# A change to a kernel

A Trainium2 kernel in raw Bass. Each change is traced through the code before it is run; then its result is given, and at the end why.

## The inputs

From the reference program:

~~~python
kernel_name = 'mk_lm_tower_d1_tok_ids768_r4_d7879d'
~~~

The reference program's inputs, by name, type and shape:

~~~text
x: int32 [8, 256]
L0_tok_emb_table: float32 [50257, 64]
L0_tok_spos0: float32 [3, 64]
L0_tok_spos1: float32 [3, 64]
L0_attn_gamma_in: float32 [192]
L0_attn_beta_in: float32 [192]
L0_attn_W_in: float32 [192, 768]
L0_attn_conv_w: float32 [384, 3]
L0_attn_conv_b: float32 [384]
L0_attn_x_proj_w: float32 [2, 384, 44]
L0_attn_dt_w: float32 [2, 12, 384]
L0_attn_dt_b: float32 [2, 384]
L0_attn_A_log: float32 [2, 384, 16]
L0_attn_D_skip: float32 [2, 384]
L0_attn_merge_w: float32 [2]
L0_attn_gamma_out: float32 [384]
L0_attn_beta_out: float32 [384]
L0_attn_W_out: float32 [384, 192]
L0_ffn_router_w: float32 [8, 192]
L0_ffn_probe_w: float32 [24, 192]
L0_ffn_router_emb: float32 [8, 24]
L0_ffn_fatigue: float32 [8]
L0_ffn_energy: float32 [8]
L0_ffn_w_fast1: float32 [8, 192, 768]
L0_ffn_w_slow1: float32 [8, 192, 768]
L0_ffn_h_fast1: float32 [8, 192, 768]
L0_ffn_m_gate1: float32 [8]
L0_ffn_b1: float32 [8, 768]
L0_ffn_w_fast2: float32 [8, 768, 192]
L0_ffn_w_slow2: float32 [8, 768, 192]
L0_ffn_h_fast2: float32 [8, 768, 192]
L0_ffn_m_gate2: float32 [8]
L0_ffn_b2: float32 [8, 192]
~~~

## The kernel

This version passes the check below. Parts that the changes do not touch are left out, as marked.

~~~python
import concourse.bass as bass
from concourse import mybir
from contextlib import ExitStack
FP32 = mybir.dt.float32
BF16 = mybir.dt.bfloat16
I32 = mybir.dt.int32
U32 = mybir.dt.uint32
ALU = mybir.AluOpType
ACT = mybir.ActivationFunctionType
AX = mybir.AxisListType
P = 128
BATCH, SEQ = 8, 256
TOK = BATCH * SEQ
TILES = TOK // P
SUB = 64
NPOS = 3
C = 192
KT, KC = 2, C // 2
DI = 384
DB = DI // P
NS = 16
RANK = 12
GT = 512
NG = TOK // GT
TG = GT // P
SG = GT // SEQ
PAIR = 2
UG = 2 * (NS // PAIR)
NU = NG * UG
IG = UG * DB
ITEMS = NG * IG
E, H = 8, 768
HB = H // P
HT = TILES // 2
STATES, C_BUFS = 4, 3
SP = 3
DR = 24
RC = E + DR + 1 + E
EPS = 1e-5
CH_CONV, CH_CB, CH_DTB, CH_ALOG, CH_D = 0, 3, 4, 6, 38
CH = 40
SHIFT = P.bit_length() - 1
TOP = 2
RAWS = 3
SLOTS = (TOP * TOK - E) // P + E
BATCHES = (0, 2, 8, 16, 24, 32, SLOTS)
HH = H // 2
GATE_W = 2 * TG * DI
class Steps:
    def __init__(self, eng, sem, base=0):
        self.eng, self.sem, self.base, self.n = eng, sem, base, 0
    def __call__(self, ins):
        ins.then_inc(self.sem, 1)
        self.n += 1
    def wait(self):
        self.eng.wait_ge(self.sem, self.base + self.n)
    def then(self, ins):
        self(ins)
        self.wait()
def build(nc, tok, emb, spos, pos, chan, w_in, gb_in, xproj, dt_w, gb_out, w_out, merge, w_route, emb_t,
          energy, fatigue, gates12, b1, b2, wf1, ws1, hf1, wf2, ws2, hf2, gates_dram, b_rows, x_rows, y_rows, out):
    ctx = ExitStack()
    with ctx:
        def sb(name, shape, dt=FP32):
            return ctx.enter_context(nc.sbuf_tensor(name, shape, dt))
        def sem(name):
            return ctx.enter_context(nc.semaphore(name))
        tok_sb = sb("tok_sb", [P, TILES], I32)
        ident = sb("ident", [P, P])
        chan_sb = sb("chan_sb", [P, DB, CH])
        neg_a = sb("neg_a", [P, DB, 2, NS])
        d_merged = sb("d_merged", [P, DB])
        skip = sb("skip", [P, DB, P])
        gb_in_sb = sb("gb_in_sb", [KC, KT, 2])
        merge_sb = sb("merge_sb", [P, 2])
        row_scale = sb("row_scale", [P, 1])
        w_route_sb = sb("w_route_sb", [KC, KT, RC])
        emb_t_sb = sb("emb_t_sb", [DR, E])
        energy_sb = sb("energy_sb", [P, E])
        fatigue_sb = sb("fatigue_sb", [P, E])
        mg_sb = sb("mg_sb", [P, 2, E])
        b2_sb = sb("b2_sb", [E, C])
        eps_sb = sb("eps_sb", [P, 1])
        zeros = sb("zeros", [P, PAIR, SG])
        ones = sb("ones", [P, P])
        iota_e = sb("iota_e", [P, E])
        iota_i = sb("iota_i", [P, E], I32)
        iota_p = sb("iota_p", [P, P])
        iota_pi = sb("iota_pi", [P, P], I32)
        before = sb("before", [P, P])
        row_ii = sb("row_ii", [P, TOP, TILES], I32)
        row_lo_i = sb("row_lo_i", [P, TOP, TILES], I32)
        row_lo = sb("row_lo", [P, TOP, TILES])
        row_id = sb("row_id", [P, TOP, TILES])
        row_hi = sb("row_hi", [P, TOP, TILES])
        spare = sb("spare", [P, SLOTS])
        spare_i = sb("spare_i", [P, SLOTS], I32)
        ln_in = sb("ln_in", [P, TILES, C])
        ln_flat = ln_in[:].rearrange("p a b -> p (a b)")
        resid = sb("resid", [P, TILES, C])
        stats = sb("stats", [P, TILES, 6])
        mv = sb("mv", [P, TILES, 2])
        rs = sb("rs", [P, TILES])
        mv2 = sb("mv2", [P, TILES, 2])
        rs2 = sb("rs2", [P, TILES])
        nt1 = sb("nt1", [P, TILES])
        nt2 = sb("nt2", [P, TILES])
        gain = sb("gain", [P, E])
        gain_r = sb("gain_r", [P, E])
        gain_p = sb("gain_p", [P, E])
        gain_1 = sb("gain_1", [P, E])
        bias_e = sb("bias_e", [P, E])
        emb_sq = sb("emb_sq", [DR, E])
        y_sum = sb("y_sum", [P, TILES])
        y_neg = sb("y_neg", [P, TILES])
        y_sq = sb("y_sq", [P, TILES])
        ARENA = 44032
        arena = sb("arena", [P, ARENA])
        used = [0]
        def cut(shape, dt=FP32, parts=P):
            n = 1
            for s in shape:
                n *= s
            words = n if dt != BF16 else n // 2
            assert used[0] + words <= ARENA, used[0]
            v = arena[0:parts, used[0]:used[0] + words]
            used[0] += words
            if dt != FP32:
                v = v.bitcast(dt)
            if len(shape) == 2:
                v = v.rearrange("p (a b) -> p a b", b=shape[1])
            if len(shape) == 3:
                v = v.rearrange("p (a b c) -> p a b c", b=shape[1], c=shape[2])
            if len(shape) == 4:
                v = v.rearrange("p (a b c d) -> p a b c d", b=shape[1], c=shape[2], d=shape[3])
            return v
        u_all = [cut([DB, GT]) for _ in range(NG)]
        y_all = [m.rearrange("p a b -> p (a b)").rearrange("p (t d) -> p t d", d=DI) for m in u_all]
        temps = used[0]
        dt_all = [[cut([DB, GT]) for _ in range(2)] for _ in range(NG)]
        bt = cut([TILES, 2 * NS])
        fronts = used[0]
        c_bc = [None] + [cut([PAIR, GT]) for _ in range(C_BUFS - 1)]
        decay = [[cut([PAIR, GT]) for _ in range(DB)] for _ in range(2)]
        state = [cut([PAIR, GT]) for _ in range(STATES)]
        ODD = P + 1
        xt_flat = [cut([PAIR * TG * DI + DB * (ODD - P)]) for _ in range(2)]
        dtu_t = [[ln_flat[:, TG * DI * d:TG * DI * (d + 1)].rearrange("p (t c) -> p t c", t=TG) for d in range(2)],
                 [cut([TG, DI]) for _ in range(2)]]
        def xt(i, n, t, blk=None):
            at, step = DI * (TG * n + t), ODD if (n, t) == (PAIR - 1, TG - 1) else P
            if blk is not None:
                return xt_flat[i][:, at + step * blk:at + step * blk + P]
            return xt_flat[i][:, at:at + DB * step].rearrange("p (b c) -> p b c", b=DB)[:, :, 0:P]
        dtu = cut([DB, GT])
        c_bc[0] = cut([PAIR, GT])
        scan_end = used[0]
        dtu_at = scan_end - PAIR * GT - DB * GT
        used[0] = temps
        conv = [cut([DB, GT]) for _ in range(2)]
        sz = [cut([TG, DI]) for _ in range(2)]
        gate_in = [cut([2, TG, DI]) for _ in range(2)]
        used[0] = fronts
        w_in_sb = cut([KT, 2 * DI], parts=KC)
        pos_sb = cut([2, C])
        spos_sb = cut([2, NPOS, SUB])
        w_probe = cut([C], parts=DR)
        w_x = cut([DB, P])
        dt_w_sb = cut([DI], parts=64)
        gb_out_sb = cut([2, DI])
        after_params = used[0]
        rows = cut([TILES, SUB])
        sel_d = cut([TILES, 2, NPOS])
        sel_e = cut([TILES, 2, NPOS])
        sel_w = cut([TILES, 2, NPOS])
        sel_m = cut([TILES, 2])
        sel_s = cut([TILES, 2])
        sel_r = cut([TILES, 2])
        mix = [cut([HT, SUB]) for _ in range(2)]
        used[0] = after_params
        lb = [cut([GT]) for _ in range(2)]
        sp_pos, sp_e, sp_w = zip(*[[cut([DB, GT]) for _ in range(3)] for _ in range(SP)])
        assert used[0] <= dtu_at, (used[0], dtu_at)
        used[0] -= 3 * DB * GT
        xn = [cut([TG, C]) for _ in range(2)]
        xn_t = [cut([KT, GT], parts=KC) for _ in range(2)]
        used[0] = 0
        slot_rows = cut([SLOTS, C])
        slot_flat = slot_rows.rearrange("p a b -> p (a b)")
        HOT_B, HOT_A = TOP * TILES * P // 2, TOP * TILES * SLOTS
        PART = TOP * TILES // 4
        hot_b = slot_flat[:, 0:HOT_B].bitcast(BF16).rearrange("p (a b) -> p a b", b=P)
        hot_a = slot_flat[:, HOT_B:HOT_B + HOT_A].bitcast(BF16).rearrange("p (a h b) -> p a h b", b=SLOTS, h=2)
        is_slot = slot_flat[:, HOT_B + HOT_A:HOT_B + 2 * HOT_A].rearrange("p (a b) -> p a b", b=SLOTS)
        w1_at = used[0]
        w1 = cut([E, KT, H], parts=KC + 1)
        w2_at = used[0]
        w2 = cut([E, HB, C])
        raw1 = [cut([KT, H], parts=KC) for _ in range(RAWS)]
        raw2 = [cut([HB, C]) for _ in range(RAWS)]
        slot_x_t = [cut([KT, P], parts=KC + 1) for _ in range(2)]
        x_cur = [cut([C]) for _ in range(2)]
        w1_cur = [cut([KT, H], parts=KC + 1), ln_flat[0:KC + 1, KT * H:2 * KT * H].rearrange("p (a b) -> p a b", b=H)]
        routed = cut([TILES, RC])
        w_out_sb = cut([DB, C])
        rt = {n: cut([TILES, E]) for n in ("a", "b", "logit", "top", "hot0", "hot1", "gate", "f")}
        rt_i = cut([TILES, E], U32)
        rt_sq = cut([TILES, DR])
        tables = used[0]
        rt_1 = {n: sb("rt1_" + n, [P, TILES]) for n in ("n2", "n", "m", "r", "tp", "d", "e", "s", "g0", "g1")}
        w2_flat = w2.rearrange("p a b c -> p (a b c)")
        w1_all = w1.rearrange("p e a b -> p (e a b)")
        def y_back(g):
            return w2_flat[:, TG * TOP * C * g:TG * TOP * C * (g + 1)].rearrange("p (t c) -> p t c", t=TG)
        LATE = E // 2
        used[0] = w1_at + LATE * KT * H
        gate_even, gate_odd = (cut([2, TG, DI]) for _ in range(2))
        assert used[0] <= w2_at
        used[0] = temps
        gate_back = [cut([2, TG, DI]), gate_odd, gate_even, gate_odd]
        used[0] = w2_at + LATE * HB * C
        y_t = [cut([DB, GT]) for _ in range(2)]
        x_g = [cut([TG, C]) for _ in range(2)]
        assert used[0] <= w2_at + E * HB * C
        x_g_t = [ln_flat[0:KC, KT * GT * i:KT * GT * (i + 1)].rearrange("p (k t) -> p k t", k=KT) for i in range(2)]
        h_t = [ln_flat[:, H * i:H * (i + 1)].rearrange("p (a b) -> p a b", b=P) for i in range(2)]
        H_BANKS = (0, 4)
        gate_t = ln_flat[0:E, 0:TOK]
        by_et = [ln_flat[:, TOK + E * TILES * i:TOK + E * TILES * (i + 1)] for i in range(8)]
        tot, run_tot, offs, not_first = (m.rearrange("p (e t) -> p e t", e=E) for m in by_et[0:4])
        full, hots, *picked = (m.rearrange("p (t e) -> p t e", e=E) for m in by_et[4:8])
        used[0] = tables
        B2_BANKS, B2_AT = (3, 4, 5, 6, 7, 0, 1, 2), P
        where_f, slot_f, place_f = (cut([TOP, TILES]) for _ in range(3))
        where_i, slot_i, place_i = (cut([TOP, TILES], I32) for _ in range(3))
        past = cut([SLOTS, E], parts=1)
        past_n = cut([SLOTS], parts=1)
        slot_expert = cut([SLOTS], I32, parts=1)
        cnt_i, cnt_s = (cut([E], I32) for _ in range(2))
        n_slots, end_slot, base_row = (cut([E]) for _ in range(3))
        held = cut([SLOTS])
        empty = cut([SLOTS])
        empty_s = cut([SLOTS])
        src_2 = cut([SLOTS], I32)
        src_row = cut([SLOTS], I32)
        dst_row = cut([SLOTS], I32)
        ps = ctx.enter_context(nc.psum_tensor("ps", [P, 8, 512], FP32))
        Y, X_BANK, T_BANK = 0, 3, 7
        y_ps = ps[:, Y:Y + DB, :].rearrange("p a b -> p (a b)")
        s_tok = sem("tokens_loaded")
        s_front = sem("front_loaded")
        s_par = sem("params_loaded")
        s_rows = [sem("rows_gathered_0"), sem("rows_gathered_1")]
        s_ln_in = sem("layer_norm_variance_ready")
        s_rstd_in = sem("layer_norm_rstd_ready")
        s_ident = sem("ident_ready")
        s_setup_v = sem("setup_vector")
        v_step = sem("vector_step")
        a_step = sem("scalar_step")
        p_step = sem("pool_step")
        s_sel_d = sem("select_logits_ready")
        s_sel_e = sem("select_exp_ready")
        s_sel_w = sem("select_weights_ready")
        s_cp = sem("row_copied")
        s_mix1 = sem("second_mix_ready")
        s_ln = sem("variance_ready")
        s_rstd = sem("rstd_ready")
        s_lnin = sem("ln_in_ready")
        s_res = sem("resid_ready")
        s_nega = sem("decay_rate_exp_ready")
        s_xn = sem("xn_ready")
        s_xn_ps = sem("xn_transposed")
        s_xn_t = sem("xn_t_ready")
        s_xi = sem("xi_ready")
        s_z = sem("z_ready")
        s_sz = sem("sz_ready")
        s_conv = sem("conv_ready")
        s_u = sem("u_ready")
        s_bt_ps = sem("b_transposed")
        s_bt = sem("b_t_ready")
        s_dtu = sem("dtu_product_ready")
        s_dtu_ps = sem("dtu_transposed")
        s_dtu_t = sem("dtu_t_ready")
        s_dt_ps = sem("dt_product")
        s_pos = sem("softplus_pos_ready")
        s_e = sem("softplus_exp_ready")
        s_c = sem("softplus_corr_ready")
        s_rc = sem("softplus_pos_corrected")
        s_l = sem("softplus_log_ready")
        s_lb_ps = sem("dt_and_b_product")
        s_lb = sem("dt_and_b_rows_ready")
        s_gate_in = sem("gate_terms_ready")
        s_gate_st = [sem("gate_terms_stored_0"), sem("gate_terms_stored_1")]
        s_gate_ld = [sem(f"gate_terms_loaded_{i}") for i in range(4)]
        s_c_st = [sem("c_rows_stored_0"), sem("c_rows_stored_1")]
        s_c_ld = [sem(f"c_broadcast_loaded_{i}") for i in range(C_BUFS)]
        s_dt = sem("dt_ready")
        s_skip = sem("skip_diagonals_ready")
        s_w_out = sem("w_out_loaded")
        s_yv = sem("y_left_banks")
        s_added = sem("layer_output_added")
        s_ln2 = sem("expert_norm_variance_ready")
        s_rstd2 = sem("expert_norm_rstd_ready")
        s_rstd_y = sem("y_norm_rstd_ready")
        s_ln_y = sem("y_norm_variance_ready")
        s_xt_a = sem("x_t_scaled_by_scalar")
        s_xt_v = sem("x_t_scaled_by_vector")
        s_x_ps = sem("x_in_banks")
        s_edge = sem("decay_edges_zeroed")
        s_decay = sem("decay_ready")
        s_scan = sem("scan_done")
        s_mul = sem("c_multiplied")
        s_sum = sem("y_summed")
        s_yn = sem("y_normed")
        s_yt_ps = sem("y_transposed")
        s_yt = sem("y_t_ready")
        s_o_ps = sem("out_product")
        s_xg = sem("x_g_ready")
        s_xg_ps = sem("x_g_transposed")
        s_xg_t = sem("x_g_t_ready")
        s_r_ps = sem("router_product")
        s_r = sem("router_sums_kept")
        s_nrm = sem("norms_summed")
        s_nrm_r = sem("norms_rooted")
        s_gd = sem("gate_difference_ready")
        s_ge = sem("gate_exp_ready")
        s_gate = sem("gates_ready")
        s_gt_ps = sem("gates_transposed")
        s_gt = sem("gates_t_ready")
        s_counted = sem("counts_read")
        s_acc = sem("accumulator_started")
        s_slow = [sem(f"slow_weights_loaded_{i}") for i in range(RAWS)]
        s_slow_w = sem("slow_weights_scaled")
        s_fast = [sem("fast_weights_added_0"), sem("fast_weights_added_1")]
        s_hebb = [sem("hebbian_weights_added_0"), sem("hebbian_weights_added_1")]
        s_w1 = sem("first_weights_ready")
        s_w2 = sem("second_weights_ready")
        s_scaled = sem("second_outputs_scaled")
        s_bias = sem("bias_row_loaded")
        s_xs = [sem("expert_inputs_stored_0"), sem("expert_inputs_stored_1")]
        s_hots = sem("hots_ready")
        s_cnt = sem("counts_product")
        s_place = sem("places_ready")
        s_held = sem("held_product")
# ... lines 345 to 366 left out
        FRONT_LOADS, PAR_LOADS = 2, 22
        DT_BANK = 2
        c_rows = b_rows
        def unit_of(u):
            g, r = divmod(u, UG)
            return g, r // 2, r % 2
        def alone(eng):
            eng.sem_inc(s_passed, 1)
# ... lines 375 to 403 left out
            def load_c(u):
                g, pair, d = unit_of(u)
                first = NS * g + PAIR * pair
                sp.dma_start(c_bc[u % C_BUFS].rearrange("p n t -> p (n t)"),
                             c_rows[d, first:first + PAIR, :].rearrange("(o n) t -> o (n t)", o=1).to_broadcast([P, PAIR * GT])).then_inc(s_c_ld[u % C_BUFS], 16)
# ... lines 409 to 482 left out
            def times_u(g, d):
                pool.wait_ge(s_dtu_ps, TG * (2 * g + d))
                g_.tensor_tensor(dtu, dt_all[g][d], u_all[g], ALU.mult).then_inc(s_dtu, 1)
# ... lines 486 to 494 left out
            def add_weights(e, first, second, added):
                g_.dma_start(w1[0:KC, e], first[e], accum_op=ALU.add).then_inc(added[e % 2], 16)
                g_.dma_start(w2[:, e], second[e], accum_op=ALU.add).then_inc(added[e % 2], 16)
            def add_fast(e):
                pool.wait_ge(s_slow_w, e + 1)
                add_weights(e, wf1, wf2, s_fast)
            def add_hebbian(e):
                pool.wait_ge(s_fast[e % 2], 32 * (e // 2 + 1))
                add_weights(e, hf1, hf2, s_hebb)
            def weights_done(e):
                pool.wait_ge(s_hebb[e % 2], 32 * (e // 2 + 1))
                pool.sem_inc(s_w1, 1)
                pool.sem_inc(s_w2, 1)
            def gather(first, end):
                for s in range(first, end):
                    g_.indirect_dma_start(out=slot_rows[:, s, :], out_offset=None, in_=x_rows,
                                          in_offset=bass.IndirectOffsetOnAxis(ap=src_row[:, s:s + 1].bitcast(U32), axis=0)).then_inc(s_gather, 16)
# ... lines 512 to 556 left out
            def moments(src, t0, n, m, done):
                for t in range(n):
                    st(v.bn_stats(stats[:, t0 + t, :], src(t)))
                st.wait()
                for t in range(n):
                    last = v.bn_aggr(m[:, t0 + t, :], stats[:, t0 + t, :])
                last.then_inc(done, 1)
            def newton(t0, n, m, root):
                var, r, a, b = m[:, t0:t0 + n, 1], root[:, t0:t0 + n], nt1[:, t0:t0 + n], nt2[:, t0:t0 + n]
                st.then(v.tensor_tensor(a, r, r, ALU.mult))
                st.then(v.scalar_tensor_tensor(b, var, EPS, a, ALU.add, ALU.mult))
                st.then(v.tensor_scalar(a, b, -0.5, 1.5, ALU.mult, ALU.add))
                st.then(v.tensor_tensor(r, r, a, ALU.mult))
            def select(h):
                half = slice(HT * h, HT * (h + 1))
                dve.wait_ge(s_rows[h], 16 * HT)
                six = rows[:, half, 0:2 * NPOS].rearrange("p t (i k) -> p t i k", k=NPOS)
                st.then(v.tensor_reduce(sel_m[:, half], six, AX.X, ALU.max))
                v.tensor_tensor(sel_d[:, half], six, sel_m[:, half].unsqueeze(3).to_broadcast([P, HT, 2, NPOS]), ALU.subtract).then_inc(s_sel_d, 1)
                dve.wait_ge(s_sel_e, h + 1)
                st.then(v.tensor_reduce(sel_s[:, half], sel_e[:, half], AX.X, ALU.add))
                st.then(v.reciprocal(sel_r[:, half], sel_s[:, half]))
                v.tensor_tensor(sel_w[:, half], sel_e[:, half], sel_r[:, half].unsqueeze(3).to_broadcast([P, HT, 2, NPOS]), ALU.mult).then_inc(s_sel_w, 1)
                dve.wait_ge(s_sel_w, h + 1)
                dve.wait_ge(s_front, 16 * FRONT_LOADS)
            def mix_in(h, i):
                half = slice(HT * h, HT * (h + 1))
                dst = ln_in[:, half, SUB * (i + 1):SUB * (i + 2)]
                for k in range(NPOS):
                    o = dst if k == 0 else mix[0]
                    st.then(v.tensor_tensor(o, spos_sb[:, i:i + 1, k, :].to_broadcast([P, HT, SUB]),
                                            sel_w[:, half, i, k:k + 1].to_broadcast([P, HT, SUB]), ALU.mult))
                    if k:
                        st.then(v.tensor_tensor(dst, dst, mix[0], ALU.add))
            def embed(h):
                half = slice(HT * h, HT * (h + 1))
                dve.wait_ge(s_cp, h + 1)
                st.then(v.scalar_tensor_tensor(
                    resid[:, half, :].rearrange("p (b t) c -> p b (t c)", t=2), ln_in[:, half, :].rearrange("p (b t) c -> p b (t c)", t=2),
                    float(C) ** 0.5, pos_sb.rearrange("p t c -> p (t c)").unsqueeze(1).to_broadcast([P, BATCH // 2, 2 * C]),
                    ALU.mult, ALU.add))
                moments(lambda t: resid[:, HT * h + t, :], HT * h, HT, mv, s_ln)
            def norm_twice(h):
                half = slice(HT * h, HT * (h + 1))
                dve.wait_ge(s_rstd, h + 1)
                newton(HT * h, HT, mv, rs)
                st.then(v.tensor_tensor(nt1[:, half], rs[:, half], rs[:, half], ALU.mult))
                v.tensor_tensor(mv2[:, half, 1], mv[:, half, 1], nt1[:, half], ALU.mult).then_inc(s_ln_in, 1)
                for t in range(HT * h, HT * (h + 1)):
                    last = v.tensor_scalar(ln_in[:, t, :], resid[:, t, :], mv[:, t, 0:1], rs[:, t:t + 1], ALU.subtract, ALU.mult)
                last.then_inc(s_lnin, 1)
                dve.wait_ge(s_lnin, h + 1)
                dve.wait_ge(s_rstd_in, h + 1)
                newton(HT * h, HT, mv2, rs2)
            def norm_in(g):
                if g >= 2:
                    dve.wait_ge(s_xn_ps, g - 1)
                for t in range(TG):
                    i = g * TG + t
                    last = v.tensor_scalar(xn[g % 2][:, t, :], ln_in[:, i, :], rs2[:, i:i + 1], None, ALU.mult)
                last.then_inc(s_xn, 1)
# ... lines 618 to 668 left out
            def correction(n):
                w, e = sp_w[n % SP], sp_e[n % SP]
                dve.wait_ge(s_e, n + 1)
                st.then(v.tensor_scalar(w, e, 1.0, None, ALU.add))
                v.scalar_tensor_tensor(w, w, -1.0, e, ALU.add, ALU.subtract).then_inc(s_c, 1)
            def dt_sum(n):
                dt = dt_all[n // 2][n % 2]
                dve.wait_ge(s_l, n + 1)
                dve.wait_ge(s_rc, n + 1)
                v.tensor_tensor(dt, sp_pos[n % SP], dt, ALU.add).then_inc(s_dt, 1)
            def times_u(g, d):
                n = 2 * g + d
                if n:
                    dve.wait_ge(s_dtu_ps, TG * n)
                v.tensor_tensor(dtu, dt_all[g][d], u_all[g], ALU.mult).then_inc(s_dtu, 1)
# ... lines 684 to 710 left out
            def keep_y(g):
                dve.wait_ge(s_sum, IG * (g + 1))
                v.tensor_copy(y_all[g].rearrange("p t c -> p (t c)"), y_ps).then_inc(s_yv, 1)
            def moments_y(g):
                dve.wait_ge(s_yv, g + 1)
                moments(lambda t: y_all[g][:, t, :], TG * g, TG, mv, s_ln_y)
            def scale_rest(u):
                g, pair, d = unit_of(u)
                n = NS * d + PAIR * pair + PAIR - 1
                dve.wait_ge(s_dtu_t, 8 * g + TG * (d + 1))
                if u >= 2:
                    dve.wait_ge(s_x_ps, DB * (u - 1))
                v.tensor_scalar(xt(u % 2, PAIR - 1, TG - 1), dtu_t[g % 2][d][:, TG - 1, :].rearrange("p (b c) -> p b c", b=DB),
                                bt[:, TG * g + TG - 1, n:n + 1], None, ALU.mult).then_inc(s_xt_v, 1)
            def keep_dtu_t(g, d, t):
                n = 8 * g + TG * d + t
                dve.wait_ge(s_dtu_ps, n + 1)
                v.tensor_copy(dtu_t[g % 2][d][:, t, :], ps[:, T_BANK, 0:DI]).then_inc(s_dtu_t, 1)
# ... lines 729 to 745 left out
            def gate_y(g):
                dve.wait_ge(s_gate_ld[g], 16)
                for t in range(TG):
                    i = TG * g + t
                    st(v.scalar_tensor_tensor(y_all[g][:, t, :], y_all[g][:, t, :], mv[:, i, 0:1], gate_back[g][:, 0, t, :],
                                              ALU.subtract, ALU.mult))
                st.wait()
                for t in range(TG):
                    i = TG * g + t
                    last = v.scalar_tensor_tensor(y_all[g][:, t, :], y_all[g][:, t, :], rs[:, i:i + 1], gate_back[g][:, 1, t, :],
                                                  ALU.mult, ALU.add)
                last.then_inc(s_yn, 1)
            def add_layer(g):
                dve.wait_ge(s_o_ps, g + 1)
                part = resid[:, TG * g:TG * (g + 1), :]
                v.tensor_tensor(part.rearrange("p (a b) c -> p a (b c)", b=2), part.rearrange("p (a b) c -> p a (b c)", b=2),
                                ps[:, 3:5, 0:2 * C], ALU.add).then_inc(s_added, 1)
                dve.wait_ge(s_added, g + 1)
                moments(lambda t: resid[:, TG * g + t, :], TG * g, TG, mv2, s_ln2)
            def norm_x(g):
                dve.wait_ge(s_rstd2, g + 1)
                newton(TG * g, TG, mv2, rs2)
                if g >= 2:
                    dve.wait_ge(s_xg_ps, g - 1)
                    dve.wait_ge(s_xs[g % 2], 16)
                for t in range(TG):
                    i = TG * g + t
                    last = v.tensor_scalar(x_g[g % 2][:, t, :], resid[:, i, :], mv2[:, i, 0:1], rs2[:, i:i + 1], ALU.subtract, ALU.mult)
                last.then_inc(s_xg, 1)
# ... lines 775 to 804 left out
            def by_tile(m):
                return m[:].unsqueeze(2).to_broadcast([P, TILES, E])
            def by_expert(m):
                return m[:].unsqueeze(1).to_broadcast([P, TILES, E])
# ... lines 809 to 866 left out
            def each(m, n):
                return m.rearrange("p k t -> p (k t)").unsqueeze(2).to_broadcast([P, TOP * TILES, n])
# ... lines 869 to 891 left out
            def relu(s, half):
                dve.wait_ge(s_h_ps, s + 1)
                if not isinstance(s, int) or s >= 2:
                    dve.wait_ge(s_o2, s)
                bank = H_BANKS[half]
                v.tensor_scalar(h_t[half].rearrange("p (a b) c -> p a (b c)", a=2), ps[:, bank:bank + 2, 0:HH], 0.0, None, ALU.max).then_inc(s_hr, 1)
            def keep(s):
                dve.wait_ge(s_o2, s + 2)
                row = slot_rows[:, bass.ds(s, 1), :].rearrange("p a c -> p (a c)") if not isinstance(s, int) else slot_rows[:, s, :]
                v.tensor_copy(row, ps[:, 3, 0:C]).then_inc(s_y, 1)
# ... lines 902 to 936 left out
            def rstd(t0, n, m, root, ready, k, done):
                act.wait_ge(ready, k)
                st.then(a.activation(nt2[:, t0:t0 + n], m[:, t0:t0 + n, 1], ACT.Ln, bias=eps_sb[:]))
                a.activation(root[:, t0:t0 + n], nt2[:, t0:t0 + n], ACT.Exp, scale=-0.5).then_inc(done, 1)
            act.wait_ge(s_setup_v, 1)
            def select_exp(h):
                half = slice(HT * h, HT * (h + 1))
                act.wait_ge(s_sel_d, h + 1)
                a.activation(sel_e[:, half], sel_d[:, half], ACT.Exp).then_inc(s_sel_e, 1)
                a.activation(ln_in[:, half, 0:SUB], rows[:, half], ACT.Copy).then_inc(s_cp, 1)
            def norm_roots(h):
                rstd(HT * h, HT, mv, rs, s_ln, h + 1, s_rstd)
                rstd(HT * h, HT, mv2, rs2, s_ln_in, h + 1, s_rstd_in)
# ... lines 950 to 953 left out
            def keep_xn_t(g):
                act.wait_ge(s_xn_ps, g + 1)
                if g >= 2:
                    act.wait_ge(s_z, TG * (g - 1))
                for k in range(KT):
                    a.activation(xn_t[g % 2][:, k, :], ps[0:KC, k, :], ACT.Identity, scale=gb_in_sb[:, k, 0:1],
                                 bias=gb_in_sb[:, k, 1:2]).then_inc(s_xn_t, 1)
# ... lines 961 to 976 left out
            def keep_lb(g):
                act.wait_ge(s_lb_ps, g + 1)
                if g >= 2:
                    act.wait_ge(s_c_st[g % 2], 32)
                a.activation(lb[g % 2], ps[:, 0, :], ACT.Copy, scale=row_scale[:]).then_inc(s_lb, 1)
            def keep_bt(g):
                act.wait_ge(s_bt_ps, g + 1)
                a.activation(bt[:, TG * g:TG * (g + 1), :], ps[:, 1, 0:TG * 2 * NS].rearrange("p (t n) -> p t n", t=TG), ACT.Copy).then_inc(s_bt, 1)
# ... lines 985 to 1013 left out
            def keep_first_dtu_t(d):
                act.wait_ge(s_dtu_ps, TG * (d + 1))
                for t in range(TG):
                    at = DT_BANK * GT + DB * GT * d + DI * t
                    a.activation(dtu_t[0][d][:, t, :], ps[:].rearrange("p a b -> p (a b)")[:, at:at + DI], ACT.Copy).then_inc(s_dtu_t, 1)
            def scale_x(u):
                g, pair, d = unit_of(u)
                act.wait_ge(s_dtu_t, 8 * g + TG * (d + 1))
                if u >= 2:
                    act.wait_ge(s_x_ps, DB * (u - 1))
                for k in range(PAIR * TG - 1):
                    n, t = divmod(k, TG)
                    col = NS * d + PAIR * pair + n
                    last = a.activation(xt(u % 2, n, t), dtu_t[g % 2][d][:, t, :].rearrange("p (b c) -> p b c", b=DB), ACT.Copy, scale=bt[:, TG * g + t, col:col + 1])
                last.then_inc(s_xt_a, 1)
            def exps(u):
                g, pair, d = unit_of(u)
                lo, hi = (1, SEQ) if d == 0 else (0, SEQ - 1)
                for blk in range(DB):
                    if u >= 2:
                        act.wait_ge(s_scan, DB * (u - 2) + blk + 1)
                    out_a = decay[d][blk].rearrange("p n (s t) -> p n s t", t=SEQ)
                    src = dt_all[g][d][:, blk, :].rearrange("p (s t) -> p s t", t=SEQ)
                    for n in range(PAIR):
                        last = a.activation(out_a[:, n, :, lo:hi], src[:, :, lo:hi], ACT.Exp,
                                            scale=neg_a[:, blk, d, PAIR * pair + n:PAIR * pair + n + 1])
                    last.then_inc(s_decay, 1)
# ... lines 1041 to 1063 left out
            def load_gate(g):
                act.dma_start(gate_back[g].rearrange("p a b c -> p (a b c)"), gates_dram[g]).then_inc(s_gate_ld[g], 16)
# ... lines 1066 to 1070 left out
            def keep_y_t(g):
                act.wait_ge(s_yt_ps, g + 1)
                if g >= 2:
                    act.wait_ge(s_o_ps, g - 1)
                a.activation(y_t[g % 2], ps[:, 0:DB, :], ACT.Copy).then_inc(s_yt, 1)
                if g == 1:
                    act.wait_ge(s_yn, g + 1)
                    load_gate(g + 2)
            def route(g):
                act.wait_ge(s_xg, g + 1)
                act.dma_start(x_rows[GT * g:GT * (g + 1), :].rearrange("(t p) c -> p t c", p=P), x_g[g % 2]).then_inc(s_xs[g % 2], 16)
                act.wait_ge(s_xg_ps, g + 1)
                if g >= 2:
                    act.wait_ge(s_r_ps, g - 1)
                a.activation(x_g_t[g % 2], ps[0:KC, 5:5 + KT, :], ACT.Copy).then_inc(s_xg_t, 1)
            def keep_routed(g):
                act.wait_ge(s_r_ps, g + 1)
                a.activation(routed[:, TG * g:TG * (g + 1), :],
                             ps[:, 7, :].rearrange("p (t c) -> p t c", t=TG)[:, :, 0:RC], ACT.Copy).then_inc(s_r, 1)
            def scale_slow(e):
                act.wait_ge(s_slow[e % RAWS], 32 * (e // RAWS + 1))
                for raw, w, parts, row in ((raw1, w1, KC, 0), (raw2, w2, P, 1)):
                    last = a.activation(w[0:parts, e], raw[e % RAWS], ACT.Copy, scale=mg_sb[0:parts, row, e:e + 1])
                last.then_inc(s_slow_w, 1)
# ... lines 1095 to 1129 left out
            def copy_x(s, half):
                act.wait_ge(s_slot_in, s + 1)
                if not isinstance(s, int) or s >= 2:
                    act.wait_ge(s_xt_ps, s - 1)
                a.activation(x_cur[half], slot_rows[:, bass.ds(s, 1), :].rearrange("p a c -> p (a c)"), ACT.Copy).then_inc(s_xc, 1)
            def keep_x_t(s, half):
                act.wait_ge(s_xt_ps, s + 1)
                if not isinstance(s, int) or s >= 2:
                    act.wait_ge(s_h_ps, s - 1)
                a.activation(slot_x_t[half][0:KC], ps[0:KC, 2, 0:KT * P].rearrange("p (k t) -> p k t", t=P), ACT.Copy).then_inc(s_xt, 1)
            def copy_w(s, half):
                e = a.value_load(slot_expert[0:1, bass.ds(s, 1)], min_val=0, max_val=E - 1)
                act.wait_ge(s_w1, e + 1)
                if not isinstance(s, int) or s >= 2:
                    act.wait_ge(s_h_ps, s - 1)
                a.activation(w1_cur[half].rearrange("p a b -> p (a b)"), w1_all[:, bass.ds(e * (KT * H), KT * H)], ACT.Copy).then_inc(s_wc, 1)
            def square(s, half):
                act.wait_ge(s_hr, s + 1)
                a.activation(h_t[half], h_t[half], ACT.Square).then_inc(s_h, 1)
# ... lines 1149 to 1176 left out
        def _(pe):
            t_ = nc.tensor
            mm = t_.matmul
            def transpose(o, src, parts, start=True, at=0):
                return mm(o, src, ident[at:at + parts, at:at + parts], start=start, stop=True, is_transpose=True, skip_group_check=True)
            pe.wait_ge(s_ident, 1)
            pe.wait_ge(s_par, 16 * (PAR_LOADS))
            def norm_transposes(g):
                pe.wait_ge(s_xn, g + 1)
                for t in range(TG):
                    for k in range(KT):
                        last = transpose(ps[0:KC, k, P * t:P * t + P], xn[g % 2][:, t, KC * k:KC * k + KC], P)
                last.then_inc(s_xn_ps, 1)
# ... lines 1190 to 1208 left out
            def projections(g):
                pe.wait_ge(s_u, DB * (g + 1))
                if g:
                    pe.wait_ge(s_lb, g)
                for blk in range(DB):
                    last = mm(ps[:, 0, :], w_x[:, blk, :], u_all[g][:, blk, :], start=blk == 0, stop=blk == DB - 1)
                last.then_inc(s_lb_ps, 1)
# ... lines 1216 to 1240 left out
            def dtu_transposes(g, d, t, at):
                for blk in range(DB):
                    c = at + P * blk
                    last = transpose(ps[:, c // GT, c % GT:c % GT + P], dtu[:, blk, P * t:P * t + P], P)
                last.then_inc(s_dtu_ps, 1)
# ... lines 1246 to 1250 left out
            def x_transposes_of(i):
                u, blk = divmod(i, DB)
                if blk == 0:
                    pe.wait_ge(s_xt_a, u + 1)
                    pe.wait_ge(s_xt_v, u + 1)
                if i >= 2:
                    pe.wait_ge(s_scan, i - 1)
                for n in range(PAIR):
                    for t in range(TG):
                        last = transpose(ps[:, X_BANK + PAIR * (i % 2) + n, P * t:P * t + P], xt(u % 2, n, t, blk), P)
                last.then_inc(s_x_ps, 1)
            def add(i):
                g, k = divmod(i, IG)
                blk = i % DB
                pe.wait_ge(s_mul, i + 1)
                if g and k == 0:
                    pe.wait_ge(s_yv, g)
                for n in range(PAIR):
                    for t in range(TG):
                        c = t * DB + blk
                        first = k == 0 and n == 0 and (t == 0 or c // 4 != (c - DB) // 4)
                        last = transpose(y_ps[:, P * c:P * c + P], state[i % STATES][:, n, P * t:P * t + P], P, start=first)
                last.then_inc(s_sum, 1)
            def skip_term(g, t):
                for blk in range(DB):
                    c = t * DB + blk
                    mm(y_ps[:, P * c:P * c + P], u_all[g][:, blk, P * t:P * t + P], skip[:, blk, :], start=False, stop=True,
                       skip_group_check=True)
# ... lines 1279 to 1283 left out
            LAG = 3
# ... lines 1285 to 1301 left out
            def y_transposes(g):
                pe.wait_ge(s_yn, g + 1)
                if g:
                    pe.wait_ge(s_yt, g)
                for t in range(TG):
                    for blk in range(DB):
                        last = transpose(ps[:, blk, P * t:P * t + P], y_all[g][:, t, P * blk:P * blk + P], P)
                last.then_inc(s_yt_ps, 1)
            def out_product(g):
                pe.wait_ge(s_yt, g + 1)
                if g:
                    pe.wait_ge(s_added, g)
                for t in range(TG):
                    for blk in range(DB):
                        last = mm(ps[:, 3 + t // 2, C * (t % 2):C * (t % 2) + C], y_t[g % 2][:, blk, P * t:P * t + P], w_out_sb[:, blk, :],
                                  start=blk == 0, stop=blk == DB - 1)
                last.then_inc(s_o_ps, 1)
# ... lines 1319 to 1364 left out
            def expert_of(s):
                return t_.value_load(slot_expert[0:1, bass.ds(s, 1)], min_val=0, max_val=E - 1)
            def x_transposes(s, half):
                pe.wait_ge(s_xc, s + 1)
                for k in range(KT):
                    last = transpose(ps[0:KC, 2, P * k:P * k + P], x_cur[half][:, KC * k:KC * k + KC], P)
                last.then_inc(s_xt_ps, 1)
            def first_product(s, half):
                pe.wait_ge(s_wc, s + 1)
                pe.wait_ge(s_xt, s + 1)
                if not isinstance(s, int) or s >= 2:
                    pe.wait_ge(s_hr, s - 1)
                for j in range(HB):
                    for k in range(KT):
                        last = mm(ps[:, H_BANKS[half] + j // 3, P * (j % 3):P * (j % 3) + P], w1_cur[half][0:KC + k, k, P * j:P * j + P],
                                  slot_x_t[half][0:KC + k, k, :], start=k == 0, stop=k == KT - 1)
                last.then_inc(s_h_ps, 1)
            def second_product(s, half, e):
                pe.wait_ge(s_w2, e + 1)
                pe.wait_ge(s_h, s + 1)
                pe.wait_ge(s_y, s + 1)
                for j in range(HB):
                    last = mm(ps[:, 3, 0:C], h_t[half][:, j, :], w2_all[:, bass.ds(e * (HB * C) + j * C, C)], start=j == 0, stop=j == HB - 1)
                last.then_inc(s_o2, 1)
# ... lines 1389 to 1395 left out
            def slot(s, half):
                first_product(s, half)
                if not (isinstance(s, int) and s == SLOTS - 1):
                    x_transposes(s + 1, 1 - half)
                second_product(s - 1, 1 - half, expert_of(s - 1))
# ... lines 1401 to 1406 left out
def _positions():
    import numpy as np
    depth = C // 2
    depths = (np.arange(depth, dtype=np.float32) / np.float32(depth))[None, :]
    rates = (np.float32(1.0) / np.power(np.float32(10000.0), depths)).astype(np.float32)
    rad = np.arange(SEQ, dtype=np.float32)[:, None] * rates
    table = np.concatenate([np.sin(rad), np.cos(rad)], axis=-1).astype(np.float32)
    return np.ascontiguousarray(table.reshape(SEQ // P, P, C).transpose(1, 0, 2))
def kernel(**inputs):
# ... lines 1416 to 1419 left out
    def per_channel(m, blocks):
        return m.reshape((blocks, m.shape[0] // blocks) + m.shape[1:]).swapaxes(0, 1)
    def per_expert(m, blocks):
        return m.reshape(E, blocks, m.shape[1] // blocks, m.shape[2]).transpose(0, 2, 1, 3)
# ... lines 1424 to 1454 left out
    aps = {k: nc.dram_tensor(k, m.shape, mybir.dt.from_np(m.dtype), kind="ExternalInput").ap() for k, m in arrays.items()}
    out = nc.dram_tensor("out", (TOK, C), FP32, kind="ExternalOutput").ap()
    gates_dram = nc.dram_tensor("gates_dram", (NG, P, GATE_W), FP32, kind="Internal").ap()
    b_rows = nc.dram_tensor("b_rows", (2, NG * NS, GT), FP32, kind="Internal").ap()
    x_rows = nc.dram_tensor("x_rows", (TOK, C), FP32, kind="Internal").ap()
    y_rows = nc.dram_tensor("y_rows", (TOP * TOK + SLOTS * P, C), FP32, kind="Internal").ap()
# ... lines 1461 to 1464 left out
~~~

## The check

Each version is built for the chip and then run in the instruction-level simulator with its race detector on. The run must end, and the outputs must be finite and agree with the reference within bounds. A version can fail by a data race, a semaphore race, a deadlock, NaN or inf, wrong values, a read of memory that it has not written, or a refusal by the build. The simulator fills memory that was never written with NaN and refuses most reads of bytes that still belong to an earlier tile. The race detector takes semaphore waits and drains, with what follows from them, as order. Queue order serves between TensorE's matmuls and transposes, except in the row-tile case below; on another engine it does not order a compute instruction's write after an earlier compute instruction's read, whatever the distance. It also counts as data races, when nothing orders them, two engines on one PSUM bank and 32-partition quadrant, reads included; two matmuls from different row tiles of one tiling mode into one bank and quadrant; and two Pool instructions in which different Q7 cores both read or both write the same 16 partitions, the cores being counted from each operand's start partition. A wait on an engine's compute instruction covers its earlier compute instructions. Most reads of SBUF or PSUM bytes last written under another tensor's name are refused, padding included.

## Change 1, to the kernel above

~~~diff
--- before.py
+++ after.py
@@ -46,6 +46,7 @@
 BATCHES = (0, 2, 8, 16, 24, 32, SLOTS)
 HH = H // 2
 GATE_W = 2 * TG * DI
+SKEW, LINE = 6, 16
 class Steps:
     def __init__(self, eng, sem, base=0):
         self.eng, self.sem, self.base, self.n = eng, sem, base, 0
@@ -136,11 +137,15 @@
             return v
         u_all = [cut([DB, GT]) for _ in range(NG)]
         y_all = [m.rearrange("p a b -> p (a b)").rearrange("p (t d) -> p t d", d=DI) for m in u_all]
+        used[0] += SKEW
         temps = used[0]
         dt_all = [[cut([DB, GT]) for _ in range(2)] for _ in range(NG)]
+        used[0] += LINE - SKEW
         bt = cut([TILES, 2 * NS])
         fronts = used[0]
+        used[0] += SKEW
         c_bc = [None] + [cut([PAIR, GT]) for _ in range(C_BUFS - 1)]
+        used[0] += LINE - SKEW
         decay = [[cut([PAIR, GT]) for _ in range(DB)] for _ in range(2)]
         state = [cut([PAIR, GT]) for _ in range(STATES)]
         ODD = P + 1
~~~

### Trace

1. Hunks.
   - Hunk 1 adds `SKEW, LINE = 6, 16`.
   - Hunk 2 advances `used[0]` by 6 words before `temps`, by 10 before `bt`, by 6 after `fronts` and by 10 before `decay`. It touches only word offsets inside `arena`; no semaphore, PSUM bank, shape or instruction changes.

2. Space. Old and new starts:
   - `temps` 6144 to 6150; `dt_all` ends at 18438.
   - `bt` 18432 to 18448; `fronts` 18944 to 18960.
   - `c_bc[1]` 18966, `c_bc[2]` 19990..21014.
   - `decay` 21024..27168, `state` 27168..31264, `xt_flat` 31264..37414, `dtu_t[1]` 37414..40486.
   - `dtu` 40486..42022, `c_bc[0]` 42022..43046.

   The total stays under `ARENA` 44032. The late tables start at 42256 and end at 43112, which also fits. The `arena` allocation does not grow.

3. Asserts. `dtu_at` = 43046 − 1024 − 1536 = 40486. Parameters take 4032 words, `lb` 1024 and the softplus set 13824, so `used[0]` = 18960 + 18880 = 37840, within 40486. `gate_odd` ends at 7488 + 12288 = 19776, equal to `w2_at`. Both hold.

4. Does the `temps` overlay still match `dt_all`? `conv` is 6150..9222, `sz` ends at 12294 and `gate_in` at 18438, exactly the end of `dt_all`. `bt` starts ten words later, so gate terms cannot reach it. `gate_back[0]` is again exactly `dt_all[0]`, 6150..9222.

5. The skew inside the front overlay: parameters start at `fronts` but `c_bc[1]` at `fronts`+6. Could a scan buffer meet a parameter that its waits do not cover? Offsets from `fronts`:
   - `w_in_sb` 0..1536, `pos_sb` ..1920, `spos_sb` ..2304, `w_probe` ..2496, `w_x` ..2880, `dt_w_sb` ..3264, `gb_out_sb` ..4032.
   - `c_bc[1]` 6..1030 meets only `w_in_sb`. `c_bc[2]` 1030..2054 meets `w_in_sb`, `pos_sb` and `spos_sb`; formerly 1024..2048 met the same three.
   - `decay[0][0]` 2064..3088 meets `spos_sb` through `dt_w_sb`, as at 2048..3072. `decay[0][1]` 3088..4112 meets `dt_w_sb`, `gb_out_sb` and `lb[0]`, the old set.

6. Softplus and norm overlay, same offsets.
   - `decay[0][2]` 4112..5136 meets `lb` and `sp_pos[0]` from 5056; formerly it ended at 5120.
   - `decay[1][2]` 7184..8208 meets `sp_e[0]` and `sp_w[0]` from 8128, as before.
   - `state` boundaries 8208, 9232, 10256, 11280, 12304 cross none of 9664, 11200, 12736 relative to their former places.
   - `xt_flat[0]` 12304..15379 and `xt_flat[1]` 15379..18454 keep their partners, with `pos` 2 ending at 15808 and `w` 2 at 18880. The Vector slice of `xt_flat[0]`, 14992..15379, still meets both `xn` buffers (boundary 15040).
   - `dtu_t[1][0]` 18454..19990 still meets only `sp_w[2]`.

7. The late overlay stays at zero-based offsets, so the scan buffers slide by 6 to 32 words under it. Is there a new pair?
   - `slot_rows` ends at 7488, inside `dt_all[0][0]` as before.
   - `w1[e]` edges are 7488+1536e against 6150+1536k: a distance of 1338 instead of 1344, so no edge passes another. `w1[7]` 18240..19776 meets `dt_all[3][1]`, `bt` and `c_bc[1]`, the old set.
   - `w2` edges 20928, 22080, 23232, 24384, 25536, 26688, 27840 sit between unchanged neighbours; the closest is 22080 against `decay[0][1]` at 22048 (was 22016).
   - `y_t[1]` 25920..27456 still meets `state[0]`; `x_g[0]` ends at 28224, past `state[1]` at 28192.
   - The `raw1` edge 30528 lies in `state[3]`; `raw2` and `slot_x_t` meet `xt_flat` and `dtu_t[1][0]` as before. `w_out_sb` 40144..40720 meets `dtu_t[1][1]` and `dtu`; `rt_sq` meets `dtu` and `c_bc[0]`.

8. One new pair of a scan buffer and a late table appears: `src_row` is 43034..43073 and `c_bc[0]` now ends at 43046, where it ended at 43014. The slot tables depend on routing. `add` waits `s_mul` before raising `s_sum`, `keep_y` waits `s_sum`, and `gate_y`, `s_yn`, `s_yt_ps`, `s_o_ps` and the routing chain follow. The multiply that reads `c_bc[0]` is therefore complete before any routed count can exist. The writer of `src_row` is left out; its neighbour `src_2` already shared `c_bc[0]`.

9. Operand legality. New starts are whole words, so fp32 and int32 views keep element alignment, the only start rule the Trainium skill's SBUF page gives for engines and plain DMAs. `load_c` writes at byte 75864, divisible by 4. Start partitions are unchanged, so no quadrant changes. The bf16 views `hot_a` and `hot_b` come from offset 0 and do not move.

10. Unwritten bytes. The 32 skipped words belong to no view: each `cut` takes its own slice, and `y_all` re-views one `u_all` buffer, not a run across buffers. Most of them are covered later by whole cuts that write before reading. Parts of constants, kernel, route and scan are left out; the printed lines address the arena through `cut` views only.

11. Weighing: no increment or wait changed, space holds, and the scan buffers' overlaps keep their partners apart from `src_row` under `c_bc[0]`. That is the riskiest new access, closed by `pe.wait_ge(s_mul, i + 1)` and the chain to routing. The forecast is a pass.

Verdict before the run: it passes the check (chance of passing: 95 in 100).

### Result

The version passed the check. It also gave the right result on a Trainium2 chip.

## Why change 1 passed

A near version failed with a data race:

~~~text
RaceCondition: Single-core race (core 0)
WRITE(arena) without proper synchronization with prior op READ(arena) which is Pool instruction #42, but this WRITE is only synchronized with Pool instructions through #40.
Prior Instruction I-353 :  PL TensorTensor out=[dt.float32@arena_set+13824:[[44032, 128], [1, 1536]]] in=[dt.float32@arena_set+9216:[[44032, 128], [1, 1536]], dt.float32@arena_set+22608:[[44032, 128], [0, 4], [1, 384]]] op=AluOpType.mult  update:S[gate_terms_ready]++1
[cut]
~~~

From that version to this one:

~~~diff
--- before.py
+++ after.py
@@ -138,6 +138,6 @@
         u_all = [cut([DB, GT]) for _ in range(NG)]
         y_all = [m.rearrange("p a b -> p (a b)").rearrange("p (t d) -> p t d", d=DI) for m in u_all]
+        used[0] += SKEW
         temps = used[0]
-        used[0] += SKEW
         dt_all = [[cut([DB, GT]) for _ in range(2)] for _ in range(NG)]
         used[0] += LINE - SKEW
~~~

The fragile place is the shared region at `temps`. `dt_all` and the earlier `conv`, `sz` and `gate_in` lie on the same words, and existing waits are placed for pairs that share whole 1536-word blocks.

In this version `used[0] += SKEW` stands before `temps = used[0]`, so both layouts start at 6150. `conv` ends at 9222, exactly where `dt_all[0][1]` ends and `sz[0]` begins.

In the near version the skew came after `temps`. The overlay started at 6144 while `dt_all` started at 6150. `sz[0]` then began at 9216, the message's first input, but `dt_all[0][1]` covered 7686..9222, so six words were shared. The output at 13824 is the second half of `gate_in[0]`, and 22608 is the second row of `gb_out_sb`.

The message names the Pool read but not the write. The writer is likely one that fills `dt_all[0][1]`: `dt_sum` rewrites it in place, and the lines of the write before that are left out. It was ordered with Pool only through #40, while the read is #42. The passing kernel is protected because `dt_all[0][1]` ends at 9222 there, where `sz[0]` starts. The deciding rule comes from the check and the message: a compute instruction's write needs a wait or an explicit drain, or what follows from them, to order it after another compute instruction's earlier read of the same bytes.

The trace in hindsight. Step 4 decided it: `conv` 6150..9222, `gate_in` ending at 18438 and `gate_back[0]` equal to `dt_all[0]` show the common start that the near version lost.

Step 10 is false in "The 32 skipped words belong to no view". All 32 lie in late views: 6144..6150 in `slot_rows`, 18438..18448 and 18960..18966 in `w1`, 21014..21024 in `w2`. Its next sentence half corrects this with "Most of them".

Steps 5 and 6 omit the `rows`, `sel` and `mix` overlay; recounted, `decay` keeps its partners there.

Step 8 rested on the left-out writer of `src_row`; the clean run settles that doubt for the checker.

To carry over. When padding shifts buffers in a hand-cut arena, check that an overlay whose waits are placed for pairs that share whole blocks takes its start after the same shift, and recount each block boundary of every overlay for a pair the existing waits were not placed for.
